# A change to a kernel

A Trainium2 kernel in Tile. Each change is traced through the code before it is run; then its result is given, and at the end why.

## The inputs

From the reference program:

~~~python
kernel_name = 'mk_seq_postln_d2_jaxref_r8_89d953'
~~~

The reference program's inputs, by name, type and shape:

~~~text
L0_attn_x: float32 [32, 256, 128]
L0_attn_w_qkv: float32 [384, 128]
L0_attn_w_out: float32 [128, 128]
L0_attn_b_out: float32 [128]
L0_ffn_W_fc: float32 [512, 128]
L0_ffn_ln_w: float32 [512]
L0_ffn_ln_b: float32 [512]
L0_ffn_W_proj: float32 [128, 512]
L1_attn_ln_g: float32 [128]
L1_attn_ln_b: float32 [128]
L1_attn_W_kv: float32 [128, 256]
L1_attn_W_x: float32 [16, 16]
L1_attn_W_xa: float32 [16, 16]
L1_attn_W_out: float32 [128, 128]
L1_ffn_w_gate: int32 [384, 128]
L1_ffn_w_up: int32 [384, 128]
L1_ffn_w_down: int32 [128, 384]
~~~

## The kernel

This version passes the check below.

~~~python
import math
from contextlib import ExitStack
import concourse.bass as bass
import concourse.tile as tile
from concourse import mybir
from concourse.masks import make_identity
from concourse._compat import with_exitstack
F32 = mybir.dt.float32
F32R = mybir.dt.float32r
I32 = mybir.dt.int32
AF = mybir.ActivationFunctionType
ALU = mybir.AluOpType
AX = mybir.AxisListType
PSUM = bass.MemoryType.PSUM
P = 128
D = 128
H = 16
S = 256
NB = 32
GB = 2
NG = NB // GB
GW = 2
NQK = 2
GT = GW * GB
TOK = GT * P
HID0 = 512
HID1 = 384
NC0 = HID0 // P
NC1 = HID1 // P
SCALE = 1.0 / 127.0
LN_EPS = 1e-5
VW = 129
@with_exitstack
def fused_kernel(
    ctx: ExitStack,
    tc: tile.TileContext,
    x,
    w_qkvT,
    w_outT,
    b_out,
    cos_t,
    sin_t,
    w_fcT,
    ln_w0,
    ln_b0,
    w_projT,
    ln_g1,
    ln_b1,
    w_kv,
    w_xT,
    w_out1,
    w_gateT,
    w_upT,
    w_downT,
    out,
):
    nc = tc.nc
    xv = x.rearrange("(g b p t) d -> g p b t d", g=NG, b=GB, p=P)
    ov = out.rearrange("(g b p t) d -> g p b t d", g=NG, b=GB, p=P)
    const = ctx.enter_context(tc.tile_pool(name="const", bufs=1))
    xpool = ctx.enter_context(tc.tile_pool(name="xpool", bufs=1))
    psA = ctx.enter_context(tc.tile_pool(name="psA", bufs=2, space=PSUM))
    psB = ctx.enter_context(tc.tile_pool(name="psB", bufs=2, space=PSUM))
    psC = ctx.enter_context(tc.tile_pool(name="psC", bufs=2, space=PSUM))
    psM = ctx.enter_context(tc.tile_pool(name="psM", bufs=2, space=PSUM))
    wk = ctx.enter_context(tc.tile_pool(name="wk", bufs=2))
    ep = ctx.enter_context(tc.tile_pool(name="ep", bufs=6))
    qkp = ctx.enter_context(tc.tile_pool(name="qkp", bufs=3))
    sm = ctx.enter_context(tc.tile_pool(name="sm", bufs=4))
    X = {}
    def load_x(g):
        X[g] = xpool.tile([P, GT, D], F32, tag="X", name=f"X{g}", bufs=7)
        nc.sync.dma_start(X[g].rearrange("p (b t) d -> p b t d", b=GB), xv[g])
    def cload(name, ap, shape, dt=F32, tag=None):
        t = const.tile(shape, dt, name=name) if tag is None else wk.tile(shape, dt, tag=tag, name=name, bufs=1 if tag in ("t1", "t2", "gt") else 2)
        nc.sync.dma_start(t, ap)
        return t
    load_x(0)
    ident = const.tile([P, P], F32, name="ident")
    make_identity(nc, ident)
    wqkv = cload("wqkv", w_qkvT, [P, 3 * D])
    cosT = cload("cosT", cos_t, [P, 2 * D])
    sinT = cload("sinT", sin_t, [P, 2 * D])
    wout0 = cload("wout0", w_outT, [P, D])
    bout = cload("bout", b_out.rearrange("(o d) -> o d", o=1).broadcast_to([P, D]), [P, D])
    wfc_raw = cload("wfc_raw", w_fcT, [P, HID0], tag="t1")
    wpj_raw = cload("wpj_raw", w_projT.rearrange("(c p) d -> p c d", p=P), [P, NC0, D], tag="t2")
    lnw = cload("lnw", ln_w0.rearrange("(c p) -> p c", p=P), [P, NC0])
    lnb = cload("lnb", ln_b0.rearrange("(c p) -> p c", p=P), [P, NC0])
    lng1 = cload("lng1", ln_g1.rearrange("(p o) -> p o", o=1), [P, 1])
    lnb1 = cload("lnb1", ln_b1.rearrange("(p o) -> p o", o=1), [P, 1])
    wkv = cload("wkv", w_kv, [P, 2 * D])
    wx = cload("wx", w_xT.rearrange("(o h) g -> o (h g)", o=1).broadcast_to([P, H * H]), [P, H * H])
    wout1 = cload("wout1", w_out1, [P, D])
    wg_i = cload("wg_i", w_gateT, [P, HID1], I32, tag="xhi")
    wu_i = cload("wu_i", w_upT, [P, HID1], I32, tag="xlo")
    wd_i = cload("wd_i", w_downT.rearrange("(c p) d -> p c d", p=P), [P, NC1, D], I32, tag="gt")
    ones = const.tile([P, P], F32, name="ones")
    nc.vector.memset(ones, 1.0)
    nhalf = const.tile([P, 1], F32, name="nhalf")
    nc.vector.memset(nhalf, -0.5)
    zero8 = const.tile([8, TOK], F32, name="zero8")
    nc.vector.memset(zero8, 0.0)
    QKB = {}
    for l in range(2):
        for i in range(NQK):
            t = const.tile([P, 2, 4, TOK], F32R, name=f"QK{l}_{i}")
            nc.gpsimd.memset(t.bitcast(F32), 0.0)
            nc.sync.dma_start(
                t[3:P:16, 1].bitcast(F32).rearrange("p c (x t) -> p (c x) t", t=P),
                ones[0:8].unsqueeze(1).broadcast_to([8, 4 * GT, P]),
            )
            QKB[l, i] = t
    V0 = [const.tile([P, GW, H, 32], F32, name=f"V0_{i}") for i in range(2)]
    for t in V0:
        nc.gpsimd.memset(t, 0.0)
        for c in range(4):
            nc.gpsimd.memset(t[:, :, 4 * c : 4 * c + 4, 9 * (c % 2) + 8 : 9 * (c % 2) + 9], 1.0)
    V1 = [const.tile([P, GW, 4, VW], F32, name=f"V1_{i}") for i in range(3)]
    for t in V1:
        nc.gpsimd.memset(t[:, :, :, D : D + 1], 1.0)
    def ternary(raw, n, name):
        q = const.tile([P, n], F32R, name=name)
        rs = sm.tile([P, 1], F32, name=name + "_rs")
        nc.vector.tensor_reduce(rs, raw, AX.X, ALU.add, apply_absolute_value=True)
        ps = psM.tile([P, 512], F32, tag="m", name=name + "_ps")
        nc.tensor.matmul(ps[:, 0:1], ones, rs, start=True, stop=True)
        th = sm.tile([P, 1], F32, name=name + "_th")
        nth = sm.tile([P, 1], F32, name=name + "_nth")
        cnt = float(P * n)
        nc.vector.tensor_scalar(th, ps[:, 0:1], 1.0 / cnt, 1e-6, ALU.mult, ALU.add)
        nc.vector.tensor_scalar(nth, th, -0.5, None, ALU.mult)
        nc.vector.tensor_scalar(th, th, 0.5, None, ALU.mult)
        pos = wk.tile([P, n], F32, tag="hn", name=name + "_pos", bufs=1)
        nc.vector.tensor_scalar(pos, raw, th, None, ALU.is_gt)
        nc.vector.scalar_tensor_tensor(q, raw, nth, pos, ALU.is_lt, ALU.subtract)
        nc.vector.tensor_scalar(q, q.bitcast(F32), -1.0, None, ALU.mult)
        return q
    wfc = ternary(wfc_raw, HID0, "wfc")
    wpj = ternary(wpj_raw.rearrange("p c d -> p (c d)"), HID0, "wpj").rearrange("p (c d) -> p c d", c=NC0)
    cb_ps = psM.tile([P, 512], F32, tag="m", name="cb_ps")
    for c in range(NC0):
        nc.tensor.matmul(
            cb_ps[:, 0:1], wpj[:, c, :].bitcast(F32), lnb[:, c : c + 1], start=(c == 0), stop=(c == NC0 - 1)
        )
    cb = const.tile([P, 1], F32, name="cb")
    nc.vector.tensor_copy(cb, cb_ps[:, 0:1])
    wg = const.tile([P, HID1], F32R, name="wg")
    nc.vector.tensor_copy(wg, wg_i)
    wu = const.tile([P, HID1], F32R, name="wu")
    nc.vector.tensor_copy(wu, wu_i)
    wd = const.tile([P, NC1, D], F32, name="wd")
    nc.vector.tensor_copy(wd, wd_i)
    def rstd_of(mv, n, nm):
        rstd = sm.tile([P, n], F32, tag="rstd", name=f"rstd{nm}")
        nb = sm.tile([P, n], F32, tag="nb", name=f"nb{nm}")
        nc.gpsimd.tensor_scalar(rstd, mv[:, :, 1], LN_EPS, None, ALU.add)
        nc.gpsimd.tensor_tensor(rstd, rstd, nhalf.broadcast_to([P, n]), ALU.pow)
        nc.gpsimd.tensor_tensor(nb, mv[:, :, 0], rstd, ALU.mult)
        nc.gpsimd.tensor_scalar(nb, nb, -1.0, None, ALU.mult)
        return rstd, nb
    def stats(y, n, nm):
        st = sm.tile([P, n, 6], F32, tag="st", name=f"st{nm}")
        mv = sm.tile([P, n, 2], F32, tag="mv", name=f"mv{nm}")
        for t in range(n):
            nc.vector.bn_stats(st[:, t, :], y[:, t, :])
            nc.vector.bn_aggr(mv[:, t, :], st[:, t, :])
        return rstd_of(mv, n, nm)
    def normalise(dst, y, rstd, nb, n):
        for t in range(n):
            nc.scalar.activation(dst[:, t, :], y[:, t, :], AF.Identity, bias=nb[:, t : t + 1], scale=rstd[:, t : t + 1])
    def psm(nm, n=TOK):
        return psM.tile([P, n], F32, tag="m", name=nm)
    def transposes(src, n, nm):
        ps = psm(f"tp{nm}", n * P)
        for t in range(n):
            nc.tensor.transpose(ps[:, t * P : (t + 1) * P], src[:, t, :], ident)
        return ps
    QK = {}
    VV = {}
    ACC = {}
    def stack(l, g, hi, lo):
        q = QKB[l, g % NQK]
        for b in range(GB):
            QK[l, GB * g + b] = q[:, :, :, b * S : (b + 1) * S]
        nc.sync.dma_start(q[3:P:16, 0].bitcast(F32), zero8.unsqueeze(1).broadcast_to([8, 4, TOK]))
        for c in range(4):
            rows = slice(32 * c, 32 * c + 32)
            for w in range(2):
                for s_ in range(3):
                    src = lo if s_ == 2 - w else hi
                    nc.sync.dma_start(q[s_:P:4, w, c, :].bitcast(F32), src[w][rows].bitcast(F32))
            yield
    def prep0(g):
        nm = f"p{g}"
        x4 = X[g]
        pt = transposes(x4, GT, nm)
        xT = wk.tile([P, TOK], F32, tag="xT", name=f"xT{nm}")
        nc.scalar.copy(xT, pt)
        yield
        t1 = wk.tile([P, 2, TOK], F32, tag="t1", name=f"t1{nm}", bufs=1)
        t2 = wk.tile([P, 2, TOK], F32, tag="t2", name=f"t2{nm}", bufs=1)
        for w in range(2):
            ps = psm(f"pqk{nm}_{w}")
            for t in range(GT):
                nc.tensor.matmul(
                    ps[:, t * D : (t + 1) * D],
                    xT[:, t * P : (t + 1) * P],
                    wqkv[:, w * D : (w + 1) * D],
                    start=True,
                    stop=True,
                )
            ps2 = ps.rearrange("p (b k) -> p b k", b=GB)
            nc.vector.tensor_tensor(
                t1[:, w].rearrange("p (b k) -> p b k", b=GB),
                ps2,
                cosT.unsqueeze(1).broadcast_to([P, GB, S]),
                ALU.mult,
            )
            ps3 = ps2.rearrange("p b (h e d) -> p b h e d", e=2, d=4)
            t23 = t2[:, w].rearrange("p (b h e d) -> p b h e d", b=GB, e=2, d=4)
            sn3 = sinT.rearrange("p (h e d) -> p h e d", e=2, d=4)
            for e in range(2):
                nc.vector.tensor_tensor(
                    t23[:, :, :, e, :],
                    ps3[:, :, :, 1 - e, :],
                    sn3[:, :, e, :].unsqueeze(1).broadcast_to([P, GB, 2 * H, 4]),
                    ALU.mult,
                )
            nc.gpsimd.tensor_tensor(t1[:, w], t1[:, w], t2[:, w], ALU.add)
            yield
        pv = psm(f"pv{nm}")
        for t in range(GT):
            nc.tensor.matmul(
                pv[:, t * D : (t + 1) * D],
                xT[:, t * P : (t + 1) * P],
                wqkv[:, 2 * D : 3 * D],
                start=True,
                stop=True,
            )
        v = wk.tile([P, GT, D], F32, tag="v0", name=f"v{nm}")
        nc.scalar.copy(v.rearrange("p t d -> p (t d)"), pv)
        VV[0, g] = v
        yield
        hi = wk.tile([P, 2, TOK], F32R, tag="qhi", name=f"qhi{nm}", bufs=1)
        lo = wk.tile([P, 2, TOK], F32R, tag="qlo", name=f"qlo{nm}", bufs=1)
        for w in range(2):
            pt = psm(f"qT{nm}_{w}")
            for t in range(GT):
                nc.tensor.transpose(pt[:, t * P : (t + 1) * P], t1[:, w, t * P : (t + 1) * P], ident)
            nc.scalar.copy(hi[:, w], pt)
            nc.vector.tensor_tensor(lo[:, w], pt, hi[:, w].bitcast(F32), ALU.subtract)
            yield
        yield from stack(0, g, [hi[:, 0], hi[:, 1]], [lo[:, 0], lo[:, 1]])
    def prep1(g):
        nm = f"r{g}"
        x4 = X[g]
        xn = wk.tile([P, GT, D], F32, tag="xn", name=f"xn{nm}", bufs=1)
        rstd, nb = stats(x4, GT, nm)
        yield
        normalise(xn, x4, rstd, nb, GT)
        yield
        pt = transposes(xn, GT, nm)
        hT = wk.tile([P, TOK], F32, tag="xT", name=f"hT{nm}")
        nc.scalar.activation(hT, pt, AF.Identity, bias=lnb1, scale=lng1)
        yield
        ps = psm(f"pq{nm}")
        nc.tensor.matmul(ps, wkv[:, 0:D], hT, start=True, stop=True)
        hi = wk.tile([P, 2, TOK], F32R, tag="qhi", name=f"qhi{nm}", bufs=1)[:, 0]
        lo = wk.tile([P, 2, TOK], F32R, tag="qlo", name=f"qlo{nm}", bufs=1)[:, 0]
        nc.scalar.copy(hi, ps)
        nc.vector.tensor_tensor(lo, ps, hi.bitcast(F32), ALU.subtract)
        yield
        yield from stack(1, g, [hi, hi], [lo, lo])
        pv = psm(f"pv{nm}")
        for t in range(GT):
            nc.tensor.matmul(
                pv[:, t * D : (t + 1) * D], hT[:, t * P : (t + 1) * P], wkv[:, D : 2 * D], start=True, stop=True
            )
        v = wk.tile([P, GT, D], F32, tag="v1", name=f"v{nm}")
        nc.scalar.copy(v.rearrange("p t d -> p (t d)"), pv)
        VV[1, g] = v
        yield
    def maxes(l, b):
        nm = f"{l}_{b}"
        q = QK[l, b]
        M = sm.tile([P, GW, H], F32, tag="M", name=f"M{nm}")
        for c in range(4):
            for r in range(4):
                h = 4 * c + r
                rr = slice(32 * r, 32 * r + 32)
                pa = psA.tile([P, 2, S], F32, tag="a", name=f"pa{nm}_{h}")
                for it in range(2):
                    nc.tensor.matmul(
                        pa[:, it, :],
                        q[rr, 0, c, it * P : (it + 1) * P],
                        q[rr, 1, c, :],
                        start=True,
                        stop=True,
                        tile_position=(32 * r, 0),
                    )
                nc.vector.tensor_reduce(M[:, :, h], pa, AX.X, ALU.max)
                yield
        MN = sm.tile([P, GW, H, 2], F32R, tag="MN", name=f"MN{nm}")
        nc.vector.tensor_scalar(MN[:, :, :, 0], M, -1.0, None, ALU.mult)
        nc.vector.scalar_tensor_tensor(
            MN[:, :, :, 1], M, -1.0, MN[:, :, :, 0].bitcast(F32), ALU.mult, ALU.subtract
        )
        pm = psm(f"pm{nm}", S)
        for t in range(GW):
            nc.tensor.transpose(
                pm[0:32, t * P : (t + 1) * P], MN[:, t].rearrange("p h x -> p (h x)").bitcast(F32), ident
            )
        mT = sm.tile([32, S], F32R, tag="mT", name=f"mT{nm}", bufs=2)
        nc.scalar.copy(mT, pm[0:32, :])
        for c in range(4):
            nc.sync.dma_start(q[3:P:16, 0, c, :].bitcast(F32), mT[8 * c : 8 * c + 8, :].bitcast(F32))
        yield
    def expo(l, b, c, r, scale):
        q = QK[l, b]
        rr = slice(32 * r, 32 * r + 32)
        pb = psB.tile([P, 2, S], F32, tag="b", name=f"pb{l}_{b}_{c}{r}")
        for jt in range(2):
            nc.tensor.matmul(
                pb[:, jt, :],
                q[rr, 1, c, jt * P : (jt + 1) * P],
                q[rr, 0, c, :],
                start=True,
                stop=True,
                tile_position=(32 * r, 0),
            )
        e = ep.tile([P, 2, S], F32, tag=f"e{l}", name=f"e{l}_{b}_{c}{r}", bufs=9 if l == 0 else 3)
        nc.scalar.activation(e, pb, AF.Exp, scale=scale)
        return e
    def attend0(b):
        v0 = V0[b % 2]
        vc = VV[0, b // GB][:, GW * (b % GB) : GW * (b % GB) + GW, :].rearrange("p t (cp x d) -> p t cp x d", cp=2, d=8)
        v0v = v0.rearrange("p t (cp x) k -> p t cp x k", cp=2)
        for ci in range(2):
            for t in range(GW):
                nc.gpsimd.tensor_copy(
                    v0v[:, t, :, 4 * ci : 4 * ci + 4, 9 * ci : 9 * ci + 8], vc[:, t, :, 4 * ci : 4 * ci + 4, :]
                )
        oT = wk.tile([P, 2, S], F32, tag="oT", name=f"oT{b}")
        ACC[0, b] = oT
        es = {}
        def flush(cp):
            po = psC.tile([P, S], F32, tag="c", name=f"po{b}_{cp}")
            for ci in range(2):
                for jt in range(2):
                    for r in range(4):
                        nc.tensor.matmul(
                            po[32 * r : 32 * r + 32, :],
                            v0[:, jt, 8 * cp + 4 * ci + r, :],
                            es[2 * cp + ci, r][:, jt, :],
                            start=(ci == 0 and jt == 0),
                            stop=(ci == 1 and jt == 1),
                            tile_position=(0, 32 * r),
                        )
            nc.scalar.copy(oT[:, cp, :], po)
        for c in range(4):
            for r in range(4):
                es[c, r] = expo(0, b, c, r, 1.0 / math.sqrt(8.0))
                if r == 0 and c == 2:
                    flush(0)
                yield
        flush(1)
        yield
    def post0(b):
        nm = f"q{b}"
        oT = ACC.pop((0, b))
        x2 = X[b // GB][:, GW * (b % GB) : GW * (b % GB) + GW, :]
        xb = wk.tile([P, GW, D], F32, tag="xb", name=f"xb{nm}", bufs=1)
        nc.gpsimd.tensor_tensor(xb, x2, bout.unsqueeze(1).broadcast_to([P, GW, D]), ALU.add)
        otok = wk.tile([P, GW, D], F32, tag="otok", name=f"otok{nm}")
        tp = psm(f"ot{nm}").rearrange("p (a k) -> p a k", k=P)
        for it in range(2):
            for cp in range(2):
                nc.tensor.transpose(tp[:, 2 * it + cp, :], oT[:, cp, it * P : (it + 1) * P], ident)
        tpv = tp.rearrange("p a (r k) -> p a r k", k=32)
        rd = sm.tile([P, 4, 2, 4], F32, tag="rd0", name=f"rd{nm}")
        ov4 = otok.rearrange("p t (cp k) -> p (t cp) k", cp=2)
        for ci in range(2):
            nc.vector.reciprocal(rd[:, :, ci, :], tpv[:, :, :, 9 * ci + 8])
            nc.vector.tensor_tensor(
                ov4[:, :, 32 * ci : 32 * ci + 32].rearrange("p a (r d) -> p a r d", d=8),
                tpv[:, :, :, 9 * ci : 9 * ci + 8],
                rd[:, :, ci, :].unsqueeze(3).broadcast_to([P, 4, 4, 8]),
                ALU.mult,
            )
        yield
        yield from outproj(b, otok, wout0, xb, nm)
    def outproj(b, otok, w, res, nm):
        x2 = X[b // GB][:, GW * (b % GB) : GW * (b % GB) + GW, :]
        pt = transposes(otok, GW, nm + "o")
        oTT = wk.tile([P, S], F32, tag="xT", name=f"oTT{nm}")
        nc.scalar.copy(oTT, pt)
        yield
        py = psm(f"py{nm}", S).rearrange("p (t d) -> p t d", d=D)
        for t in range(GW):
            nc.tensor.matmul(py[:, t, :], oTT[:, t * P : (t + 1) * P], w, start=True, stop=True)
        y = wk.tile([P, GW, D], F32, tag="y2", name=f"y{nm}")
        nc.vector.tensor_tensor(y, py, res, ALU.add)
        yield
        rstd, nb = stats(y, GW, nm)
        yield
        normalise(x2, y, rstd, nb, GW)
        yield
    def split_T(x4, nm):
        pt = transposes(x4, GT, nm)
        hi = wk.tile([P, TOK], F32R, tag="xhi", name=f"xhi{nm}")
        lo = wk.tile([P, TOK], F32R, tag="xlo", name=f"xlo{nm}")
        nc.scalar.copy(hi, pt)
        nc.vector.tensor_tensor(lo, pt, hi.bitcast(F32), ALU.subtract)
        return hi, lo
    def ffn0(g):
        nm = f"f{g}"
        x4 = X[g]
        hi, lo = split_T(x4, nm)
        yield
        hn = wk.tile([P, GT, HID0], F32, tag="hn", name=f"hn{nm}", bufs=1)
        for t in range(GT):
            ph = psm(f"ph{nm}_{t}", HID0)
            nc.tensor.matmul(ph, hi[:, t * P : (t + 1) * P], wfc, start=True, stop=False)
            nc.tensor.matmul(ph, lo[:, t * P : (t + 1) * P], wfc, start=False, stop=True)
            nc.scalar.activation(hn[:, t, :], ph, AF.Gelu)
        yield
        st = sm.tile([P, GT, 6], F32, tag="st", name=f"st{nm}")
        mv = sm.tile([P, GT, 2], F32, tag="mv", name=f"mv{nm}")
        for t in range(GT):
            nc.vector.bn_stats(st[:, t, :], hn[:, t, :])
            nc.vector.bn_aggr(mv[:, t, :], st[:, t, :])
            yield
        rstd, nb = rstd_of(mv, GT, nm)
        yield
        for t in range(GT):
            normalise(hn[:, t : t + 1, :], hn[:, t : t + 1, :], rstd[:, t : t + 1], nb[:, t : t + 1], 1)
            yield
        pp = psC.tile([P, TOK], F32, tag="c", name=f"pp{nm}")
        for c in range(NC0):
            pt = transposes(hn[:, :, c * P : (c + 1) * P], GT, f"{nm}_{c}")
            hh = wk.tile([P, TOK], F32R, tag="xhi", name=f"hh{nm}_{c}")
            hl = wk.tile([P, TOK], F32R, tag="xlo", name=f"hl{nm}_{c}")
            nc.scalar.activation(hh, pt, AF.Copy, scale=lnw[:, c : c + 1])
            nc.vector.scalar_tensor_tensor(hl, pt, lnw[:, c : c + 1], hh.bitcast(F32), ALU.mult, ALU.subtract)
            nc.tensor.matmul(pp, wpj[:, c, :], hh, start=(c == 0), stop=False)
            nc.tensor.matmul(pp, wpj[:, c, :], hl, start=False, stop=(c == NC0 - 1))
            yield
        yT = wk.tile([P, GT, P], F32, tag="gt", name=f"yT{nm}", bufs=1)
        nc.scalar.activation(yT.rearrange("p t d -> p (t d)"), pp, AF.Identity, bias=cb)
        yield
        pt = transposes(yT, GT, nm + "y")
        y = wk.tile([P, GT, D], F32, tag="y", name=f"y{nm}", bufs=1)
        nc.vector.tensor_tensor(y, pt.rearrange("p (t d) -> p t d", d=D), x4, ALU.add)
        yield
        rstd, nb = stats(y, GT, nm + "y")
        yield
        normalise(x4, y, rstd, nb, GT)
        yield
    def attend1(b):
        v = VV[1, b // GB][:, GW * (b % GB) : GW * (b % GB) + GW, :]
        acc = wk.tile([P, GW, D], F32, tag="acc", name=f"acc{b}")
        ACC[1, b] = acc
        wx4 = wx.rearrange("p (h g) -> p h g", h=H)
        v4 = v.rearrange("p t (g d) -> p t g d", d=8)
        k = [0]
        def make_v(c):
            vv = V1[(4 * b + c) % 3]
            for jt in range(2):
                for hh in range(4):
                    nc.gpsimd.tensor_tensor(
                        vv[:, jt, hh, 0:D].rearrange("p (g d) -> p g d", d=8),
                        v4[:, jt],
                        wx4[:, 4 * c + hh, :].unsqueeze(2).broadcast_to([P, H, 8]),
                        ALU.mult,
                    )
            return vv
        vvs = {0: make_v(0), 1: make_v(1)}
        yield
        pend = []
        def flush(c, r, e):
            h = 4 * c + r
            pd = psC.tile([P, 2, S], F32, tag="c", name=f"pd{b}_{h}")
            for it in range(2):
                for jt in range(2):
                    nc.tensor.matmul(
                        pd[:, it, 0:VW],
                        e[:, jt, it * P : (it + 1) * P],
                        vvs[c][:, jt, r, :],
                        start=(jt == 0),
                        stop=(jt == 1),
                    )
            rd = sm.tile([P, 2], F32, tag="rd", name=f"rd{b}_{h}")
            nc.vector.reciprocal(rd, pd[:, :, D])
            for it in range(2):
                a = acc[:, it, :]
                if h == 0:
                    nc.vector.tensor_scalar(a, pd[:, it, 0:D], rd[:, it : it + 1], None, ALU.mult)
                else:
                    nc.vector.scalar_tensor_tensor(a, pd[:, it, 0:D], rd[:, it : it + 1], a, ALU.mult, ALU.add)
        for c in range(4):
            for r in range(4):
                e = expo(1, b, c, r, 1.0)
                if pend:
                    flush(*pend.pop())
                if r == 1 and c >= 1 and c + 1 < 4:
                    vvs[c + 1] = make_v(c + 1)
                pend.append((c, r, e))
                yield
        flush(*pend.pop())
        yield
    def post1(b):
        nm = f"s{b}"
        x2 = X[b // GB][:, GW * (b % GB) : GW * (b % GB) + GW, :]
        yield from outproj(b, ACC.pop((1, b)), wout1, x2, nm)
    def ffn1(g):
        nm = f"h{g}"
        x4 = X[g]
        hi, lo = split_T(x4, nm)
        yield
        hn = wk.tile([P, NC1, TOK], F32, tag="hn", name=f"hn{nm}", bufs=1)
        hs = [hn[:, c, :] for c in range(NC1)]
        for c in range(NC1):
            cs = slice(c * P, (c + 1) * P)
            pg = psm(f"pg{nm}_{c}")
            nc.tensor.matmul(pg, wg[:, cs], hi, start=True, stop=False)
            nc.tensor.matmul(pg, wg[:, cs], lo, start=False, stop=True)
            nc.scalar.activation(hs[c], pg, AF.Silu, scale=SCALE)
        yield
        for c in range(NC1):
            cs = slice(c * P, (c + 1) * P)
            pu = psm(f"pu{nm}_{c}")
            nc.tensor.matmul(pu, wu[:, cs], hi, start=True, stop=False)
            nc.tensor.matmul(pu, wu[:, cs], lo, start=False, stop=True)
            nc.vector.scalar_tensor_tensor(hs[c], pu, SCALE, hs[c], ALU.mult, ALU.mult)
            yield
        py = psC.tile([P, GT, D], F32, tag="c", name=f"py{nm}")
        for t in range(GT):
            for c in range(NC1):
                nc.tensor.matmul(
                    py[:, t, :], hs[c][:, t * P : (t + 1) * P], wd[:, c, :], start=(c == 0), stop=(c == NC1 - 1)
                )
            if t % 2 == 1 and t < GT - 1:
                yield
        y = wk.tile([P, GT, D], F32, tag="y", name=f"y{nm}", bufs=1)
        nc.vector.scalar_tensor_tensor(y, py, SCALE, x4, ALU.mult, ALU.add)
        yield
        rstd, nb = stats(y, GT, nm)
        yield
        normalise(y, y, rstd, nb, GT)
        nc.sync.dma_start(ov[g], y.rearrange("p (b t) d -> p b t d", b=GB))
        yield
    def ld(g):
        load_x(g)
        yield
    events = []
    def plan(gen, n, start, dur):
        gs = [None]
        def step(last):
            if gs[0] is None:
                gs[0] = gen()
            if last:
                for _ in gs[0]:
                    pass
            else:
                next(gs[0], None)
        for i in range(n):
            events.append((start + (i + 0.5) * dur / n, len(events), step, i == n - 1))
    for g in range(NG):
        T = 2.0 * g
        if g > 0:
            plan(lambda g=g: ld(g), 1, T - 0.25, 0.1)
        plan(lambda g=g: prep0(g), 10, T, 1.9)
        plan(lambda g=g: ffn0(g), 19, T + 5.75, 1.15)
        plan(lambda g=g: prep1(g), 9, T + 7.0, 1.1)
        plan(lambda g=g: ffn1(g), 9, T + 12.95, 0.75)
        for o in range(GB):
            b = GB * g + o
            plan(lambda b=b: maxes(0, b), 17, T + o + 2.0, 1.0)
            plan(lambda b=b: attend0(b), 17, T + o + 3.15, 1.0)
            plan(lambda b=b: post0(b), 5, T + o + 4.2, 0.4)
            plan(lambda b=b: maxes(1, b), 17, T + o + 8.2, 1.0)
            plan(lambda b=b: attend1(b), 18, T + o + 9.35, 1.0)
            plan(lambda b=b: post1(b), 4, T + o + 10.45, 0.4)
    events.sort(key=lambda e: (e[0], e[1]))
    for _, _, step, last in events:
        step(last)
_NAMES = [
    "x", "w_qkvT", "w_outT", "b_out", "cos_t", "sin_t", "w_fcT", "ln_w0", "ln_b0", "w_projT",
    "ln_g1", "ln_b1", "w_kv", "w_xT", "w_out1", "w_gateT", "w_upT", "w_downT",
]
def _layout(inputs):
    import numpy as np
    perm = np.concatenate([8 * h + np.array([0, 2, 4, 6, 1, 3, 5, 7]) for h in range(H)])
    w = np.asarray(inputs["L0_attn_w_qkv"])
    rows = np.concatenate([perm, D + perm, 2 * D + np.arange(D)])
    inv = np.float32(1.0) / np.float32(10000.0) ** (np.arange(0, 8, 2, dtype=np.float32) / np.float32(8))
    ang = np.outer(np.arange(S, dtype=np.float32), inv.astype(np.float32)).astype(np.float32)
    cs, sn = np.cos(ang).astype(np.float32), np.sin(ang).astype(np.float32)
    cos8 = np.tile(np.concatenate([cs, cs], axis=1), (1, H))
    sin8 = np.tile(np.concatenate([-sn, sn], axis=1), (1, H))
    a = {
        "x": np.asarray(inputs["L0_attn_x"]).reshape(NB * S, D),
        "w_qkvT": w[rows].T,
        "w_outT": np.asarray(inputs["L0_attn_w_out"]).T,
        "b_out": inputs["L0_attn_b_out"],
        "cos_t": cos8.reshape(P, 2 * D),
        "sin_t": sin8.reshape(P, 2 * D),
        "w_fcT": np.asarray(inputs["L0_ffn_W_fc"]).T,
        "ln_w0": inputs["L0_ffn_ln_w"],
        "ln_b0": inputs["L0_ffn_ln_b"],
        "w_projT": np.asarray(inputs["L0_ffn_W_proj"]).T,
        "ln_g1": inputs["L1_attn_ln_g"],
        "ln_b1": inputs["L1_attn_ln_b"],
        "w_kv": inputs["L1_attn_W_kv"],
        "w_xT": np.asarray(inputs["L1_attn_W_x"]).T,
        "w_out1": inputs["L1_attn_W_out"],
        "w_gateT": np.asarray(inputs["L1_ffn_w_gate"]).T,
        "w_upT": np.asarray(inputs["L1_ffn_w_up"]).T,
        "w_downT": np.asarray(inputs["L1_ffn_w_down"]).T,
    }
    return {k: np.ascontiguousarray(v) for k, v in a.items()}
def kernel(**inputs):
    import numpy as np
    import concourse.bacc as bacc
    from concourse.bass_utils import run_bass_kernel_spmd
    laid = _layout(inputs)
    nc = bacc.Bacc("TRN2", target_bir_lowering=False, num_devices=1)
    arrays, args = {}, []
    for name in _NAMES:
        a = laid[name]
        arrays[f"in_{name}"] = a
        args.append(nc.dram_tensor(f"in_{name}", a.shape, mybir.dt.from_np(a.dtype), kind="ExternalInput").ap())
    args.append(nc.dram_tensor("out_0", (NB * S, D), F32, kind="ExternalOutput").ap())
    with tile.TileContext(nc) as tc:
        fused_kernel(tc, *args)
    r = run_bass_kernel_spmd(nc, [arrays], core_ids=[0])
    return np.asarray(r.results[0]["out_0"]).reshape(NB, S, D)
~~~

## The check

Each version is built for the chip and then run in the instruction-level simulator with its race detector on. The run must end, and the outputs must be finite and agree with the reference within bounds. A version can fail by a data race, a semaphore race, a deadlock, NaN or inf, wrong values, a read of memory that it has not written, or a refusal by the build. The simulator fills memory that was never written with NaN and refuses most reads of bytes that still belong to an earlier tile. Tile gives a tile its slot at its first write; tiles of one tag take their slots in the order in which the code first writes them, while other ready work may be reordered; a deadlock over slots is found when the kernel is built. The race detector takes semaphore waits and drains, with what follows from them, as order. Queue order serves between TensorE's matmuls and transposes, except in the row-tile case below; on another engine it does not order a compute instruction's write after an earlier compute instruction's read, whatever the distance. It also counts as data races, when nothing orders them, two engines on one PSUM bank and 32-partition quadrant, reads included; two matmuls from different row tiles of one tiling mode into one bank and quadrant; and two Pool instructions in which different Q7 cores both read or both write the same 16 partitions, the cores being counted from each operand's start partition. A wait on an engine's compute instruction covers its earlier compute instructions. Most reads of SBUF or PSUM bytes last written under another tensor's name are refused, padding included.

## Change 1, to the kernel above

~~~diff
--- before.py
+++ after.py
@@ -99,7 +99,7 @@
     nc.vector.memset(ones, 1.0)
     nhalf = const.tile([P, 1], F32, name="nhalf")
     nc.vector.memset(nhalf, -0.5)
-    zero8 = const.tile([8, TOK], F32, name="zero8")
+    zero8 = const.tile([8, P], F32, name="zero8")
     nc.vector.memset(zero8, 0.0)
     QKB = {}
     for l in range(2):
@@ -116,7 +116,7 @@
         nc.gpsimd.memset(t, 0.0)
         for c in range(4):
             nc.gpsimd.memset(t[:, :, 4 * c : 4 * c + 4, 9 * (c % 2) + 8 : 9 * (c % 2) + 9], 1.0)
-    V1 = [const.tile([P, GW, 4, VW], F32, name=f"V1_{i}") for i in range(3)]
+    V1 = [const.tile([P, GW, 4, VW], F32, name=f"V1_{i}") for i in range(2)]
     for t in V1:
         nc.gpsimd.memset(t[:, :, :, D : D + 1], 1.0)
     def ternary(raw, n, name):
@@ -183,7 +183,10 @@
         q = QKB[l, g % NQK]
         for b in range(GB):
             QK[l, GB * g + b] = q[:, :, :, b * S : (b + 1) * S]
-        nc.sync.dma_start(q[3:P:16, 0].bitcast(F32), zero8.unsqueeze(1).broadcast_to([8, 4, TOK]))
+        nc.sync.dma_start(
+            q[3:P:16, 0].bitcast(F32).rearrange("p c (x t) -> p (c x) t", t=P),
+            zero8.unsqueeze(1).broadcast_to([8, 4 * GT, P]),
+        )
         for c in range(4):
             rows = slice(32 * c, 32 * c + 32)
             for w in range(2):
@@ -266,8 +269,8 @@
         yield
         ps = psm(f"pq{nm}")
         nc.tensor.matmul(ps, wkv[:, 0:D], hT, start=True, stop=True)
-        hi = wk.tile([P, 2, TOK], F32R, tag="qhi", name=f"qhi{nm}", bufs=1)[:, 0]
-        lo = wk.tile([P, 2, TOK], F32R, tag="qlo", name=f"qlo{nm}", bufs=1)[:, 0]
+        hi = wk.tile([P, TOK], F32R, tag="qhi1", name=f"qhi{nm}", bufs=1)
+        lo = wk.tile([P, TOK], F32R, tag="qlo1", name=f"qlo{nm}", bufs=1)
         nc.scalar.copy(hi, ps)
         nc.vector.tensor_tensor(lo, ps, hi.bitcast(F32), ALU.subtract)
         yield
@@ -465,7 +468,7 @@
         v4 = v.rearrange("p t (g d) -> p t g d", d=8)
         k = [0]
         def make_v(c):
-            vv = V1[(4 * b + c) % 3]
+            vv = V1[c % 2]
             for jt in range(2):
                 for hh in range(4):
                     nc.gpsimd.tensor_tensor(
@@ -583,8 +586,9 @@
             plan(lambda b=b: attend1(b), 18, T + o + 9.35, 1.0)
             plan(lambda b=b: post1(b), 4, T + o + 10.45, 0.4)
     events.sort(key=lambda e: (e[0], e[1]))
-    for _, _, step, last in events:
-        step(last)
+    with tc.manual_schedule():
+        for _, _, step, last in events:
+            step(last)
 _NAMES = [
     "x", "w_qkvT", "w_outT", "b_out", "cos_t", "sin_t", "w_fcT", "ln_w0", "ln_b0", "w_projT",
     "ln_g1", "ln_b1", "w_kv", "w_xT", "w_out1", "w_gateT", "w_upT", "w_downT",
~~~

### Trace

1. Hunks in order.
   - `zero8` shrinks from [8, 512] to [8, 128] F32.
   - `V1` goes from three const buffers to two.
   - In `stack`, the zeroing DMA views its destination as "p (c x) t" and broadcasts `zero8` over 4 * GT = 16.
   - In `prep1`, `hi` and `lo` leave tags `qhi`/`qlo` (a half of [P, 2, TOK]) for new tags `qhi1`/`qlo1`, [P, TOK], bufs=1.
   - `make_v` picks `V1[c % 2]` instead of `V1[(4 * b + c) % 3]`.
   - The event loop runs inside `tc.manual_schedule()`.

2. Zeroing DMA. `q[3:P:16, 0]` is [8, 4, 512]. Splitting 512 into x=4, t=128 gives c step 512 and x step 128, which merge into 16 steps of 128, so the destination is [8, 16, 128]. The source `zero8.unsqueeze(1).broadcast_to([8, 4 * GT, P])` is also [8, 16, 128]. The memset covers all 128 columns before any event. The partition stays in dim 0. A repeated source is allowed; the Trainium skill's DMA page only warns about repeated destination elements. The same row set 3, 19, ..., 115 is zeroed, so the written bytes are unchanged.

3. Space. `V1` loses one buffer of 2\*4\*129\*4 = 4128 bytes per partition. `zero8` loses 1536. The new `qhi1` and `qlo1` add 2048 each, 4096 together. The net is 1568 bytes less than the passing version, so the build cannot run out of space here.

4. `qhi1`/`qlo1`. `nc.scalar.copy(hi, ps)` writes [P, 512] from a [P, 512] PSUM tile, and the subtract writes `lo`. `stack(1, g, [hi, hi], [lo, lo])` reads `src[w][rows]` as [32, 512], the shape the old slice gave. Both are fully written under these names before the DMAs. F32R outputs from ScalarE and VectorE are as before.

5. `V1` with two buffers. Could `make_v(c+1)` overwrite a buffer that a later `flush` still needs?
   - At b=0 the start fills V1[0] for c=0 and V1[1] for c=1.
   - (c=1, r=0) flushes (0,3), the last reader of c=0. (c=1, r=1) flushes (1,0), then writes c=2 into V1[0].
   - (c=2, r=0) flushes (1,3). (c=2, r=1) flushes (2,0), then writes c=3 into V1[1].
   - The last `flush` handles (3,3) from V1[1].
   
   Each overwrite is coded after the last read, so Tile makes the Pool write wait on the matmuls.

6. Across batches: `attend1(b)` has 18 steps from b + 9.35. Its last is at b + 10.322, and the first of b+1 is at b + 10.378. No two batches interleave, the last pair included. Column D, set to 1.0 at setup, is never touched by `vv[:, jt, hh, 0:D]`, so the denominators survive. The Pool writes all start at partition 0, so one core serves the same partitions each time.

7. `manual_schedule`. The printed lines do not define it; the name indicates that instructions keep code order. The danger is then a tile whose first write comes, in code order, before the last use of the tile whose slot it needs, where that use stands behind the write or behind work the write holds up: no reordering could rescue it. Most shared tags are therefore run by hand, with T = 2g.

8. `qhi`: `prep0` holds it from T+0.855 to T+1.805. `prep1` holds its pair from T+7.428 to T+7.917, phase 1.428 to 1.917 of the period of 2. On one shared slot these would overlap; the separate `qhi1` removes exactly that. Within each tag the groups follow one another with no overlap.

9. `xT`, two slots. `prep0` is live at phase 0.095 to 0.665, `post0` at 0.32 to 0.40, `post1` at 0.5 to 0.6. `prep1`'s `hT` is live from 1.306 to 2.039, `post0` again from 1.32 to 1.40, `post1` from 1.5 to 1.6. The next `prep0` starts at 2.095, after 2.039. At most two are live. A strict rotation would give `post1` the slot of `prep0`, but Tile allocates from a free pool, so the slot freed at 0.40 serves.

10. `e0`, nine slots. c=0 and c=1 make eight tiles and (2,0) makes the ninth; only then does `flush(0)` read eight of them. The peak is nine, exactly the count. Tiles 9 to 16 then number eight, and `flush(1)` at b+4.121 precedes the next batch's b+4.179. `e1` peaks at two of three.

11. PSUM tags. `a`, `b` and `m` tiles begin and end within one step. In `c`, `pp` spans phase 0.446 to 0.688 and `py` spans 1.408 to 1.492, so they never meet; `po` and `pd` live within one step on the other slot. The peak is two of two.

12. Single-slot tags. `hn`: `ffn0` phase 1.841 to 2.628, `ffn1` 1.075 to 1.492, apart. `y`: 0.749 to 0.870 and 1.492 to 1.658, apart. `t1`, `t2`, `gt`, `xn` and `xb` each serve one generator kind that finishes before its next start; the weight loads on them end in the setup.

13. Longer-lived tags.
    - `X`, seven slots: `ffn1` last reads X[g] at T+13.492, and X[g+7] loads at T+13.8.
    - `v0`: last read T+4.179, third write T+4.665.
    - `v1`: last `make_v(3)` at T+10.933, third write T+12.039.
    - `acc`: b+9.489 to b+10.5, with the third at b+11.489.
    - `oT`: b+3.65 to b+4.24, next at b+4.65.
    - `xhi`/`xlo`: phases 1.78 to 1.84, 0.446 to 0.628 and 0.992 to 1.325, never more than two.
    - `M`: one per layer plus none left over, below four. `mT` lives within one step.
    - `rstd`, `nb`, `st`, `mv`: at most two or three of four.

    No tag needs a slot that is still held at that point of the code.

14. With every slot free in code order, each wait points to an earlier instruction, and keeping the order on each queue cannot form a cycle. The values depend on code order, which did not change. Tile still generates the semaphores inside the block as far as the printed lines show.

15. Weighing: the riskiest new elements are the fixed order with exactly full tags (`e0` at nine, `xT` and `c` at two) and the reuse of `V1[c % 2]`. The first is closed by the event times and by slots coming from a free pool. The second is closed by `flush(*pend.pop())` preceding `make_v(c + 1)`. The remaining doubt is the unseen definition of `manual_schedule`, where a deadlock would be the likely failure. The forecast is that the version passes.

Verdict before the run: it passes the check (chance of passing: 83 in 100).

### Result

The version passed the check.

## Why change 1 passed

A near version deadlocked:

~~~text
DeadlockException: Deadlock detected!
Tile qhir0_1711 (needed by I-1713, InstTensorCopy from kernel.py::271) is waiting for a slot of tag 'qhi' of pool 'wk' (bufs=1); all of that tag's slots are held by qhip3_1512.
Tile pa0_5_9_1752 (needed by I-1753, InstMatmult from kernel.py::294) is waiting for a slot of tag 'a' of pool 'psA' (bufs=2); all of that tag's slots are held by pa0_5_7_1715, pa0_5_8_1736.
If the tiles on a line above must be live at the same time, raise bufs= for their tag or give some of them another tag.
  line 636, in kernel: with tile.TileContext(nc) as tc:
~~~

From that version to this one:

~~~diff
--- before.py
+++ after.py
@@ -100,5 +100,5 @@
     nhalf = const.tile([P, 1], F32, name="nhalf")
     nc.vector.memset(nhalf, -0.5)
-    zero8 = const.tile([8, TOK], F32, name="zero8")
+    zero8 = const.tile([8, P], F32, name="zero8")
     nc.vector.memset(zero8, 0.0)
     QKB = {}
@@ -117,5 +117,5 @@
         for c in range(4):
             nc.gpsimd.memset(t[:, :, 4 * c : 4 * c + 4, 9 * (c % 2) + 8 : 9 * (c % 2) + 9], 1.0)
-    V1 = [const.tile([P, GW, 4, VW], F32, name=f"V1_{i}") for i in range(3)]
+    V1 = [const.tile([P, GW, 4, VW], F32, name=f"V1_{i}") for i in range(2)]
     for t in V1:
         nc.gpsimd.memset(t[:, :, :, D : D + 1], 1.0)
@@ -184,5 +184,8 @@
         for b in range(GB):
             QK[l, GB * g + b] = q[:, :, :, b * S : (b + 1) * S]
-        nc.sync.dma_start(q[3:P:16, 0].bitcast(F32), zero8.unsqueeze(1).broadcast_to([8, 4, TOK]))
+        nc.sync.dma_start(
+            q[3:P:16, 0].bitcast(F32).rearrange("p c (x t) -> p (c x) t", t=P),
+            zero8.unsqueeze(1).broadcast_to([8, 4 * GT, P]),
+        )
         for c in range(4):
             rows = slice(32 * c, 32 * c + 32)
@@ -267,6 +270,6 @@
         ps = psm(f"pq{nm}")
         nc.tensor.matmul(ps, wkv[:, 0:D], hT, start=True, stop=True)
-        hi = wk.tile([P, 2, TOK], F32R, tag="qhi", name=f"qhi{nm}", bufs=1)[:, 0]
-        lo = wk.tile([P, 2, TOK], F32R, tag="qlo", name=f"qlo{nm}", bufs=1)[:, 0]
+        hi = wk.tile([P, TOK], F32R, tag="qhi1", name=f"qhi{nm}", bufs=1)
+        lo = wk.tile([P, TOK], F32R, tag="qlo1", name=f"qlo{nm}", bufs=1)
         nc.scalar.copy(hi, ps)
         nc.vector.tensor_tensor(lo, ps, hi.bitcast(F32), ALU.subtract)
@@ -466,5 +469,5 @@
         k = [0]
         def make_v(c):
-            vv = V1[(4 * b + c) % 3]
+            vv = V1[c % 2]
             for jt in range(2):
                 for hh in range(4):
~~~

The place most likely to break is `with tc.manual_schedule():` over single-slot tags. By the plan times with T=0, `prep0(3)` first writes `qhip3` at 6.855 and last reads it in `stack` at 7.805. `prep1(0)` first writes `qhir0` at 7.428. With both on `tag="qhi"`, `bufs=1`, the second needs the slot while the first still has readers later in code order.

The near version had that shared tag. Its message says so: `qhir0_1711` waits for a slot of `qhi`, held by `qhip3_1512`. The second line, `pa0_5_9_1752` waiting on `a`, is likely a knock-on: the maxes' `tensor_reduce` comes behind the waiting `lo` subtract on VectorE.

`tag="qhi1"` and `tag="qlo1"` give `prep1` its own slots; the pairs then repeat without overlap within each tag. The two-buffer `V1` and smaller `zero8` save 5664 bytes against 4096 added.

The deciding rule, from the message: a tile waits while other tiles hold every slot of its tag. The first passing kernel had the shared tag too, but no `manual_schedule`; likely the freedom to bring ready `qhip3` reads forward protected it.

The trace in hindsight. The forecast was right. Step 8 decided it: it computed T+0.855 to T+1.805 against T+7.428 to T+7.917 and said the separate `qhi1` removes the overlap; the near run's message names that pair. Steps 9 to 13 hold on the plan times: `xT` peaks at two, `e0` at nine, `c` at two. Step 5's `V1[c % 2]` order also holds. Steps 7 and 14 rested on `manual_schedule`, whose definition is not printed; the pass settles that doubt for this program, in the build and the simulator. The run on a chip is not run.

To carry over. When a fixed schedule replaces a reordering one, list for each shared tag the first write and last read of every tile in code order, and give tiles whose spans overlap beyond `bufs` a separate tag or slot.
